# Self-attention reworked: plain fp32 probabilities and V in column halves, score matmuls in row halves, evacuation shared by the two engines

A Trainium2 kernel in raw Bass, reviewed for correctness before it was run.

## The reference

~~~python
import numpy as np
import jax
import jax.numpy as jnp
def _softmax(x, axis=-1):
    return jax.nn.softmax(x, axis=axis)
def _gelu(x):
    return jax.nn.gelu(x, approximate=True)
def _silu(x):
    return jax.nn.silu(x)
def _sigmoid(x):
    return jax.nn.sigmoid(x)
def _layernorm(x, axis=-1, eps=1e-05):
    m = jnp.mean(x, axis=axis, keepdims=True)
    v = jnp.var(x, axis=axis, keepdims=True)
    return (x - m) / jnp.sqrt(v + eps)
def _scatter_add(tgt, idx, src, axis=0):
    return tgt.at[idx].add(src)
def _segment_sum(src, seg, n):
    return jax.ops.segment_sum(src, seg, n)
kernel_name = 'mk_xattn_seq_d1_seqx_r4_9a088f'
def setup_inputs(seed: int=0):
    np.random.seed(seed)
    _w = jnp.asarray
    def _rec_inputs():
        import jax
        import jax.numpy as jnp
        _rk = jax.random.key(seed)
        x = 7.22e-05 + 1 * jax.random.normal(jax.random.fold_in(_rk, 1), (2, 1024, 256), jnp.float32)
        _lenS = 1024 - jax.random.randint(jax.random.fold_in(_rk, 7), (2,), 0, max(1, 1024 // 4) + 1, jnp.int32)
        _lenS2 = 64 - jax.random.randint(jax.random.fold_in(_rk, 8), (2,), 0, max(1, 64 // 4) + 1, jnp.int32)
        _ctx_768P = jax.random.normal(jax.random.fold_in(_rk, 11), (2, 16, 192), jnp.float32)
        _ctx_768c = jax.random.dirichlet(jax.random.fold_in(_rk, 511), 0.3 * jnp.ones((16,), jnp.float32), (2, 64))
        _ctx_768t = jnp.einsum('bsk,bkd->bsd', _ctx_768c, _ctx_768P)
        _ctx_768t = _ctx_768t * jax.lax.rsqrt(jnp.mean(jnp.square(_ctx_768t)) + 1e-12) * 0.953939
        ctx_768 = -0.00055796 + 0.999787 * (_ctx_768t + 0.3 * jax.random.normal(jax.random.fold_in(_rk, 611), (2, 64, 192), jnp.float32))
        return (x, ctx_768)
    x, ctx_768 = _rec_inputs()
    def _L0_xattn_setup():
        import jax, jax.numpy as jnp
        import numpy as np
        D_MODEL = 256
        D_COND = 192
        N_HEADS = 16
        D_HEAD = 64
        D_ATTN = N_HEADS * D_HEAD
        D_FF = 4 * D_MODEL
        def _layernorm(x, g, b, eps=1e-05):
            mu = jnp.mean(x, axis=-1, keepdims=True)
            var = jnp.var(x, axis=-1, keepdims=True)
            return (x - mu) * jax.lax.rsqrt(var + eps) * g + b
        def _attention(xq, xkv, wq, wk, wv, wo, bo):
            B, S, _ = xq.shape
            T = xkv.shape[1]
            q = (xq @ wq).reshape(B, S, N_HEADS, D_HEAD)
            k = (xkv @ wk).reshape(B, T, N_HEADS, D_HEAD)
            v = (xkv @ wv).reshape(B, T, N_HEADS, D_HEAD)
            scale = D_HEAD ** (-0.5)
            attn = jnp.einsum('bihd,bjhd->bhij', q, k) * scale
            attn = jax.nn.softmax(attn, axis=-1)
            out = jnp.einsum('bhij,bjhd->bihd', attn, v).reshape(B, S, D_ATTN)
            return out @ wo + bo
        key = jax.random.key(seed)
        ks = jax.random.split(key, 16)
        B, S, T = (8, 256, 64)
        n = jax.random.normal
        inp = {'x': n(ks[0], (B, S, D_MODEL), jnp.float32), 'cond_emb': n(ks[1], (B, T, D_COND), jnp.float32), 'ln1_g': jnp.ones((D_MODEL,), jnp.float32), 'ln1_b': jnp.zeros((D_MODEL,), jnp.float32), 'ln2_g': jnp.ones((D_MODEL,), jnp.float32), 'ln2_b': jnp.zeros((D_MODEL,), jnp.float32), 'ln3_g': jnp.ones((D_MODEL,), jnp.float32), 'ln3_b': jnp.zeros((D_MODEL,), jnp.float32), 'sa_wq': n(ks[2], (D_MODEL, D_ATTN), jnp.float32) * D_MODEL ** (-0.5), 'sa_wk': n(ks[3], (D_MODEL, D_ATTN), jnp.float32) * D_MODEL ** (-0.5), 'sa_wv': n(ks[4], (D_MODEL, D_ATTN), jnp.float32) * D_MODEL ** (-0.5), 'sa_wo': n(ks[5], (D_ATTN, D_MODEL), jnp.float32) * D_ATTN ** (-0.5), 'sa_bo': jnp.zeros((D_MODEL,), jnp.float32), 'ca_wq': n(ks[6], (D_MODEL, D_ATTN), jnp.float32) * D_MODEL ** (-0.5), 'ca_wk': n(ks[7], (D_COND, D_ATTN), jnp.float32) * D_COND ** (-0.5), 'ca_wv': n(ks[8], (D_COND, D_ATTN), jnp.float32) * D_COND ** (-0.5), 'ca_wo': n(ks[9], (D_ATTN, D_MODEL), jnp.float32) * D_ATTN ** (-0.5), 'ca_bo': jnp.zeros((D_MODEL,), jnp.float32), 'ff_w1': n(ks[10], (D_MODEL, 2 * D_FF), jnp.float32) * D_MODEL ** (-0.5), 'ff_b1': jnp.zeros((2 * D_FF,), jnp.float32), 'ff_w2': n(ks[11], (D_FF, D_MODEL), jnp.float32) * D_FF ** (-0.5), 'ff_b2': jnp.zeros((D_MODEL,), jnp.float32)}
        return inp
    _L0_xattn_all = _L0_xattn_setup()
    _L0_xattn_in = {k: v for k, v in _L0_xattn_all.items() if k in ('ln1_g', 'ln1_b', 'ln2_g', 'ln2_b', 'ln3_g', 'ln3_b', 'sa_wq', 'sa_wk', 'sa_wv', 'sa_wo', 'sa_bo', 'ca_wq', 'ca_wk', 'ca_wv', 'ca_wo', 'ca_bo', 'ff_w1', 'ff_b1', 'ff_w2', 'ff_b2')}
    del _L0_xattn_all
    return {'x': x, 'ctx_768': ctx_768, 'L0_xattn_ln1_g': _L0_xattn_in['ln1_g'], 'L0_xattn_ln1_b': _L0_xattn_in['ln1_b'], 'L0_xattn_ln2_g': _L0_xattn_in['ln2_g'], 'L0_xattn_ln2_b': _L0_xattn_in['ln2_b'], 'L0_xattn_ln3_g': _L0_xattn_in['ln3_g'], 'L0_xattn_ln3_b': _L0_xattn_in['ln3_b'], 'L0_xattn_sa_wq': _L0_xattn_in['sa_wq'], 'L0_xattn_sa_wk': _L0_xattn_in['sa_wk'], 'L0_xattn_sa_wv': _L0_xattn_in['sa_wv'], 'L0_xattn_sa_wo': _L0_xattn_in['sa_wo'], 'L0_xattn_sa_bo': _L0_xattn_in['sa_bo'], 'L0_xattn_ca_wq': _L0_xattn_in['ca_wq'], 'L0_xattn_ca_wk': _L0_xattn_in['ca_wk'], 'L0_xattn_ca_wv': _L0_xattn_in['ca_wv'], 'L0_xattn_ca_wo': _L0_xattn_in['ca_wo'], 'L0_xattn_ca_bo': _L0_xattn_in['ca_bo'], 'L0_xattn_ff_w1': _L0_xattn_in['ff_w1'], 'L0_xattn_ff_b1': _L0_xattn_in['ff_b1'], 'L0_xattn_ff_w2': _L0_xattn_in['ff_w2'], 'L0_xattn_ff_b2': _L0_xattn_in['ff_b2']}
def reference(x, ctx_768, L0_xattn_ln1_g, L0_xattn_ln1_b, L0_xattn_ln2_g, L0_xattn_ln2_b, L0_xattn_ln3_g, L0_xattn_ln3_b, L0_xattn_sa_wq, L0_xattn_sa_wk, L0_xattn_sa_wv, L0_xattn_sa_wo, L0_xattn_sa_bo, L0_xattn_ca_wq, L0_xattn_ca_wk, L0_xattn_ca_wv, L0_xattn_ca_wo, L0_xattn_ca_bo, L0_xattn_ff_w1, L0_xattn_ff_b1, L0_xattn_ff_w2, L0_xattn_ff_b2):
    import jax
    import jax.numpy as jnp
    def _L0_xattn_ref(x, cond_emb, ln1_g, ln1_b, ln2_g, ln2_b, ln3_g, ln3_b, sa_wq, sa_wk, sa_wv, sa_wo, sa_bo, ca_wq, ca_wk, ca_wv, ca_wo, ca_bo, ff_w1, ff_b1, ff_w2, ff_b2):
        import jax, jax.numpy as jnp
        import numpy as np
        D_MODEL = 256
        D_COND = 192
        N_HEADS = 16
        D_HEAD = 64
        D_ATTN = N_HEADS * D_HEAD
        D_FF = 4 * D_MODEL
        def _layernorm(x, g, b, eps=1e-05):
            mu = jnp.mean(x, axis=-1, keepdims=True)
            var = jnp.var(x, axis=-1, keepdims=True)
            return (x - mu) * jax.lax.rsqrt(var + eps) * g + b
        def _attention(xq, xkv, wq, wk, wv, wo, bo):
            B, S, _ = xq.shape
            T = xkv.shape[1]
            q = (xq @ wq).reshape(B, S, N_HEADS, D_HEAD)
            k = (xkv @ wk).reshape(B, T, N_HEADS, D_HEAD)
            v = (xkv @ wv).reshape(B, T, N_HEADS, D_HEAD)
            scale = D_HEAD ** (-0.5)
            attn = jnp.einsum('bihd,bjhd->bhij', q, k) * scale
            attn = jax.nn.softmax(attn, axis=-1)
            out = jnp.einsum('bhij,bjhd->bihd', attn, v).reshape(B, S, D_ATTN)
            return out @ wo + bo
        h = _layernorm(x, ln1_g, ln1_b)
        x = _attention(h, h, sa_wq, sa_wk, sa_wv, sa_wo, sa_bo) + x
        h = _layernorm(x, ln2_g, ln2_b)
        x = _attention(h, cond_emb, ca_wq, ca_wk, ca_wv, ca_wo, ca_bo) + x
        h = _layernorm(x, ln3_g, ln3_b)
        p = h @ ff_w1 + ff_b1
        a, gate = (p[..., :D_FF], p[..., D_FF:])
        h = a * jax.nn.gelu(gate, approximate=False) @ ff_w2 + ff_b2
        return h + x
    x = _L0_xattn_ref(x, ctx_768, L0_xattn_ln1_g, L0_xattn_ln1_b, L0_xattn_ln2_g, L0_xattn_ln2_b, L0_xattn_ln3_g, L0_xattn_ln3_b, L0_xattn_sa_wq, L0_xattn_sa_wk, L0_xattn_sa_wv, L0_xattn_sa_wo, L0_xattn_sa_bo, L0_xattn_ca_wq, L0_xattn_ca_wk, L0_xattn_ca_wv, L0_xattn_ca_wo, L0_xattn_ca_bo, L0_xattn_ff_w1, L0_xattn_ff_b1, L0_xattn_ff_w2, L0_xattn_ff_b2)
    return x
_drawn_inputs = setup_inputs
def setup_inputs(seed=0):
    import zlib
    import numpy as np
    out = dict(_drawn_inputs(seed))
    spreads = {'L0_xattn_ln1_g': (1.0, 0.2),
     'L0_xattn_ln1_b': (0.0, 0.1),
     'L0_xattn_ln2_g': (1.0, 0.2),
     'L0_xattn_ln2_b': (0.0, 0.338),
     'L0_xattn_ln3_g': (1.0, 0.2),
     'L0_xattn_ln3_b': (0.0, 0.1),
     'L0_xattn_sa_bo': (0.0, 0.1),
     'L0_xattn_ca_bo': (0.0, 0.1),
     'L0_xattn_ff_b1': (0.0, 0.1),
     'L0_xattn_ff_b2': (0.0, 0.1)}
    factors = {}
    for name, (base, spread) in spreads.items():
        noise = np.random.default_rng([zlib.crc32(name.encode()), seed]).standard_normal(out[name].shape)
        drawn = base * np.exp(spread * noise) if base else spread * noise
        out[name] = jnp.asarray(drawn.astype(out[name].dtype))
    for name, factor in factors.items():
        out[name] = (out[name] * factor).astype(out[name].dtype)
    return out
~~~

## The kernel before

This version passed the check below.

Parts that the change does not touch are left out, as marked.

~~~python
from contextlib import ExitStack
import concourse.bass as bass
from concourse import mybir
F32 = mybir.dt.float32
F32R = mybir.dt.float32r
ALU = mybir.AluOpType
ACT = mybir.ActivationFunctionType
AX = mybir.AxisListType.X
ds = bass.ds
P = 128
BANK = 512
EPS = 1e-5
def build_block(nc, x, cond, ln1_g, ln1_b, ln2_g, ln2_b, ln3_g, ln3_b, sa_wq, sa_wk, sa_wv, sa_wo, sa_bo,
                ca_wq, ca_wk, ca_wv, ca_wo, ca_bo, ff_w1, ff_b1, ff_w2, ff_b2, out):
    B, S, D = x.shape
    T, DC = cond.shape[1:]
    DA = sa_wq.shape[1]
    FF = ff_w2.shape[0]
    DH = 64
    NH = DA // DH
    NP = NH // 2
    NT = S // P
    KD = D // P
    NF = FF // P
    UP = 4
    NU = NP * UP
    UT = 4
    NPT = 4
    SCALE = float(DH) ** -0.5
    assert (B, S, D, T, DC, DA, FF) == (2, 1024, 256, 64, 192, 1024, 1024)
    with ExitStack() as ctx:
        def sb(name, shape, dt=F32):
            return ctx.enter_context(nc.sbuf_tensor(name, shape, dt))
        def sem(name):
            return ctx.enter_context(nc.semaphore(name))
        X = sb("X", [P, NT, D])
        hT = [sb("hT_hi", [P, KD, S], F32R), sb("hT_lo", [P, KD, S], F32R)]
        PR = sb("PR", [P, 2, UT, S])
        PT = [sb("PT_hi", [P, NPT, BANK], F32R), sb("PT_lo", [P, NPT, BANK], F32R)]
        QKT = sb("QKT", [P, 4, S], F32R)
        QKS = sb("QKS", [P, 6, S], F32R)
        VS = [sb(f"VS{h}", [P, NT, P], F32R) for h in range(2)]
        VX = sb("VX", [P, NT, P], F32R)
        WV_hi = sb("WV_hi", [P, KD, DA], F32R)
        OT = [sb("OT_hi", [P, BANK], F32R), sb("OT_lo", [P, BANK], F32R)]
        w_raw = sb("w_raw", [P, 2, KD, P])
        w_s = [sb("w_hi", [P, 2, KD, P], F32R), sb("w_lo", [P, 2, KD, P], F32R)]
        wo_raw = [sb(f"wo_raw{h}", [P, D]) for h in range(2)]
        wo_s = [[sb(f"wo_hi{h}", [P, D], F32R), sb(f"wo_lo{h}", [P, D], F32R)] for h in range(2)]
        W1 = [sb("W1_hi", [P, KD, 2 * FF], F32R), sb("W1_lo", [P, KD, 2 * FF], F32R)]
        W2 = [sb("W2_hi", [P, NF, D], F32R), sb("W2_lo", [P, NF, D], F32R)]
        ident = sb("ident", [P, P])
# ... lines 53 to 61 left out
        rs = sb("rs", [P, NT])
        nmax = sb("nmax", [P, 4])
        den = sb("den", [P, 2, UT])
        rden = sb("rden", [P, 2, UT])
        cmax = sb("cmax", [P, 2, NH])
        csum = sb("csum", [P, 2, NH])
        crec = sb("crec", [P, 2, NH])
        M_d = nc.dram_tensor("scratch_m", [2, B, P, KD, DA], F32, kind="Internal").ap()
        VW_d = nc.dram_tensor("scratch_vw", [2, B, P, NP, D], F32, kind="Internal").ap()
        V_d = nc.dram_tensor("scratch_v", [NH, P, NT, P], F32, kind="Internal").ap()
        SC = [ctx.enter_context(nc.psum_tensor(f"SC{i}", [P, 2 * BANK], F32)) for i in range(2)]
        TP = [ctx.enter_context(nc.psum_tensor(f"TP{i}", [P, BANK], F32)) for i in range(2)]
        PV = ctx.enter_context(nc.psum_tensor("PV", [P, BANK], F32))
        MISC = ctx.enter_context(nc.psum_tensor("MISC", [P, BANK], F32))
        prf = PR[:, :, :, :].rearrange("p a b n -> p (a b) n")
        z = PR[:, 0, 0:2, :].rearrange("p a n -> p (a n)").rearrange("p (t d) -> p t d", d=D)
        h32 = PR[:, 0, 2:4, :]
        wk_a, wk_b, wv_a, wv_b = prf[:, 0, :], prf[0:DC - P, 1, :], prf[:, 2, :], prf[0:DC - P, 3, :]
        kblk = prf[:, 4:6, :].rearrange("p a n -> p (a n)").rearrange("p (n b c) -> p n b c", n=NP, b=B)
        vblk = prf[:, 6:8, :].rearrange("p a n -> p (a n)").rearrange("p (n b c) -> p n b c", n=NP, b=B)
        caq = prf[:, 0:2, :]
        wqT = prf[:, 2:4, :].rearrange("p a n -> p (a n)").rearrange("p (n c) -> p n c", c=D)
        E = [PR[:, 1, i, :] for i in range(4)]
        G = [PR[:, 1, 2, i * BANK:(i + 1) * BANK] for i in range(2)]
        U32 = [PR[:, 1, 3, i * BANK:(i + 1) * BANK] for i in range(2)]
        XN = PR[:, 1, 0:2, :].rearrange("p a n -> p (a n)").rearrange("p (t d) -> p t d", d=D)
        HB = [[SC[0][:, 0:BANK], SC[0][:, BANK:2 * BANK]], [PV[:, :], MISC[:, :]]]
        WV = [WV_hi, QKS[:, 4:6, :]]
        vstage = [VS[0][:, :, :], VS[1][:, :, :], VX[:, :, :], QKS[:, 3, :].rearrange("p (k c) -> p k c", c=P)]
        VB = (MISC, PV, TP[0], TP[1])
        NV = 2 * NT
        Mx = [QKT[:, 0:2, :], QKT[:, 2:4, :]]
        vwf = QKS[:, 0:4, :].rearrange("p a n -> p (a n)").rearrange("p (l n d) -> p l n d", l=2, d=D)
        VWx = [vwf[:, 0], vwf[:, 1]]
        m_x = sem("m_x"); x_free = sem("x_free"); m_out = sem("m_out"); m_cst = sem("m_cst"); m_cnd = sem("m_cnd")
        m_kv = sem("m_kv"); m_caq = sem("m_caq"); m_cao = sem("m_cao"); m_scr = [sem(f"m_scr{i}") for i in range(4)]
        m_w = sem("m_w"); m_wo = [sem("m_wo0"), sem("m_wo1")]; m_f = [sem("m_f0"), sem("m_f1")]
        m_qk = [sem("m_qk0"), sem("m_qk1")]; m_q1 = [sem("m_q10"), sem("m_q11")]; m_v = [sem("m_v0"), sem("m_v1")]
        m_m = sem("m_m"); m_vw = sem("m_vw")
        waited = sem("waited")
# ... lines 102 to 107 left out
        s_sc = sem("s_sc"); d_max = sem("d_max"); a_exp = sem("a_exp"); d_rd = sem("d_rd")
        s_pt = sem("s_pt"); a_ph = sem("a_ph"); d_pl = sem("d_pl"); s_pv = sem("s_pv")
        a_oh = sem("a_oh"); d_ol = sem("d_ol"); s_op = sem("s_op"); d_x = sem("d_x")
        s_qkv = sem("s_qkv"); a_qkv = sem("a_qkv"); d_qkv = sem("d_qkv")
        p_wv = sem("p_wv"); s_v = sem("s_v"); a_v = sem("a_v"); d_v = sem("d_v"); m_vst = [sem(f"m_vst{i}") for i in range(4)]
        s_cs = sem("s_cs"); d_cm = sem("d_cm"); d_cs = sem("d_cs"); a_ce = sem("a_ce")
        d_csum = sem("d_csum"); d_cr = sem("d_cr"); s_ct = sem("s_ct"); a_ch = sem("a_ch"); d_cl = sem("d_cl")
        s_co = sem("s_co"); d_cx = sem("d_cx")
        s_ff = sem("s_ff"); a_g = sem("a_g"); d_u = sem("d_u"); a_uh = sem("a_uh"); d_ul = sem("d_ul")
        s_w2 = sem("s_w2"); d_fx = sem("d_fx")
        TERMS = [(0, 0), (0, 1), (1, 0)]
        PROJ = [("q", 0), ("k", 0), ("k", 1), ("q", 1)]
        NQ = len(PROJ)
        CHUNKS = 16
        def wait_apart(eng, signal, value):
            eng.wait_ge(signal, value)
            eng.sem_inc(waited, 1)
        block = ctx.enter_context(nc.Block())
        @block.sync
        def _(sp):
            def move(to, of, signal):
                sp.dma_start(to.bitcast(F32), of.bitcast(F32)).then_inc(signal, 16)
            def load_w(p):
                for m, w in enumerate((sa_wq, sa_wk)):
                    sp.dma_start(w_raw[:, m, :, :], w.rearrange("(k p) n -> p k n", p=P)[:, :, ds(p * P, P)])\
                      .then_inc(m_w, 16)
            def load_wo(h, p):
                for half in range(2):
                    sp.dma_start(wo_raw[h][64 * half:64 * half + 64, :], sa_wo[ds(p * P + 64 * h, 64), :])\
                      .then_inc(m_wo[h], 16)
            def place_q(h, half, signal):
                r, cols = slice(64 * h, 64 * h + 64), slice(half * BANK, (half + 1) * BANK)
                move(QKS[0:64, 3 * h, cols], QKT[r, 0, cols], signal)
                move(QKS[64:128, 3 * h, cols], QKT[r, 1, cols], signal)
            def place_k(h):
                r = slice(64 * h, 64 * h + 64)
                move(QKS[0:64, 3 * h + 1:3 * h + 3, :], QKT[r, 2:4, :], m_qk[h])
                move(QKS[64:128, 3 * h + 1:3 * h + 3, :], QKT[r, 2:4, :], m_qk[h])
            def load_v(h, p):
                move(VS[h][:, :, :], V_d[ds(2 * p + h, 1)].rearrange("a p k c -> p (a k) c"), m_v[h])
            cw = lambda w: (w[0:P, :], w[P:DC, :])
            def load_x(b):
                sp.dma_start(XN, x[ds(b, 1), :, :].rearrange("a (t p) d -> p (a t) d", p=P)).then_inc(m_x, 16)
            sp.dma_start(cnd[:, :], cond.rearrange("b t c -> (b t) c")).then_inc(m_cnd, 16)
            for dst, src in ((wk_a, cw(ca_wk)[0]), (wk_b, cw(ca_wk)[1]), (wv_a, cw(ca_wv)[0]), (wv_b, cw(ca_wv)[1])):
                sp.dma_start(dst, src).then_inc(m_kv, 16)
            sp.dma_start(X[:, :, :], ca_wo.rearrange("(n p) d -> p n d", p=P)).then_inc(m_cao, 16)
            for i, v in enumerate((sa_bo, ca_bo, ff_b2)):
                sp.dma_start(bias_row[:, i, :], v.rearrange("(a n) -> a n", a=1).broadcast_to([P, D])).then_inc(m_cst, 16)
            with nc.allow_non_contiguous_dma(reason="small vectors by feature"):
                for i, (g_, b_) in enumerate(((ln1_g, ln1_b), (ln2_g, ln2_b), (ln3_g, ln3_b))):
                    sp.dma_start(gb[:, i, 0, :], g_.rearrange("(k p) -> p k", p=P)).then_inc(m_cst, 16)
                    sp.dma_start(gb[:, i, 1, :], b_.rearrange("(k p) -> p k", p=P)).then_inc(m_cst, 16)
# ... lines 161 to 181 left out
            with sp.Fori(0, B) as b:
                def moves(p, first, last):
                    g, U0 = b * NP + p, b * NU + p * UP
                    if not last:
                        wait_apart(sp, p_w, g + 2)
                        load_w_next(p)
                    if not first:
                        wait_apart(sp, s_pv, NT * U0)
                        load_v(1, p)
                    wait_apart(sp, p_wo[1], g + 1)
# ... lines 192 to 203 left out
                    place_k(1)
                    place_q(1, 0, m_qk[1])
                    place_q(1, 1, m_q1[1])
                    wait_apart(sp, s_pv, NT * (U0 + 2))
                    load_v(0, p + 1)
                def load_w_next(p):
# ... lines 210 to 212 left out
                    nxt = p + 1
                    load_wo(h, nxt % NP if isinstance(nxt, int) else nxt)
                wait_apart(sp, p_w, b * NP + 1)
                load_w(1)
                wait_apart(sp, d_qkv, NQ * (b * NP) + NQ)
                place_k(0)
                place_q(0, 0, m_qk[0])
                place_q(0, 1, m_q1[0])
                for i in range(NV):
                    wait_apart(sp, d_v, b * NV + i + 1)
                    move(V_d[8 * (i % 2):8 * (i % 2) + 8, :, i // 2, :].rearrange("h p c -> p h c"), vstage[i % 4], m_vst[i % 4])
                for i in range(4):
                    wait_apart(sp, m_vst[i], 16 * (NV // 4) * (b + 1))
                load_v(0, 0)
                load_v(1, 0)
                place_k(1)
                place_q(1, 0, m_qk[1])
                place_q(1, 1, m_q1[1])
                moves(0, True, False)
                with sp.Fori(1, NP - 2) as p:
                    moves(p, False, False)
                moves(NP - 2, False, False)
                moves(NP - 1, False, True)
                for i in range(NPT):
                    sp.wait_ge(m_scr[i], 64 * (16 // NPT))
                for h in range(2):
                    wait_apart(sp, m_qk[h], 64 * (b + 1) * NP)
                    wait_apart(sp, m_q1[h], 32 * (b + 1) * NP)
                for l in range(2):
                    move(Mx[l], M_d[l, ds(b, 1)].rearrange("a p k n -> p (a k) n"), m_m)
                wait_apart(sp, s_sc, UT * NU * (b + 1))
                for l in range(2):
# ... lines 245 to 255 left out
        def _(pool):
# ... lines 257 to 295 left out
            with pool.Fori(0, B) as b:
# ... lines 297 to 334 left out
                for t in range(NT):
                    C = b * NT + t
                    pool.wait_ge(d_cr, C + 1)
                    e3 = E[t % 4].rearrange("p (h k) -> p h k", k=T)
                    nc.gpsimd.tensor_tensor(e3, e3, crec[:, t % 2, :].rearrange("p (h a) -> p h a", a=1)
                                            .to_broadcast([P, NH, T]), ALU.mult).then_inc(p_cn, 1)
                    if t == 2:
                        add_bias(1, 1)
# ... lines 343 to 351 left out
        def _(pe):
# ... lines 353 to 375 left out
            for i in range(16):
# ... lines 377 to 381 left out
                for a in range(2):
# ... lines 383 to 386 left out
                    else:
                        last = mm(o, vblk[:, i - 8, a, :], X[:, i - 8, :], start=True, stop=True)
                last.then_inc(s_pre, 1)
            def transpose_h(L, r):
# ... lines 391 to 396 left out
            with pe.Fori(0, B) as b:
                def project(n, bank):
                    kind, half = PROJ[n]
                    m = "qk".index(kind)
                    for c, (l, r) in enumerate(TERMS):
                        for k in range(KD):
                            last = mm(bank[:, :], w_s[l][:, m, k, :], hT[r][:, k, half * BANK:(half + 1) * BANK],
                                      start=(c == 0 and k == 0), stop=(c == 2 and k == KD - 1))
                    last.then_inc(s_qkv, 1)
                def scores(tau):
                    h, qt = tau // 8 % 2, tau % 8
                    for half in range(2):
                        for l in range(2):
                            last = mm(SC[tau % 2][:, half * BANK:(half + 1) * BANK], QKS[:, 3 * h, qt * P:(qt + 1) * P],
                                      QKS[:, 3 * h + 1 + l, half * BANK:(half + 1) * BANK], start=(l == 0), stop=(l == 1))
                    last.then_inc(s_sc, 1)
                def attend(U, s, j):
                    h = s // 2
                    pe.wait_ge(d_pl, NT * U + j + 1)
                    for l in range(2):
                        last = mm(PV[:, :], VS[h][:, j, :], PT[l][:, j % NPT, :], start=(j == 0 and l == 0),
                                  stop=(j == NT - 1 and l == 1))
                    last.then_inc(s_pv, 1)
                def project_out(U, h, k):
                    for i in (2 * k, 2 * k + 1):
                        for c, (l, r) in enumerate(TERMS):
                            last = mm(MISC[:, D * (i % 2):D * (i % 2) + D], OT[l][:, i * P:(i + 1) * P],
                                      wo_s[h][r][:, :], start=(c == 0), stop=(c == 2))
                    last.then_inc(s_op, 1)
                for r in range(2):
                    transpose_h(3 * b, r)
                pe.wait_ge(d_hl, 4 * (3 * b) + 4)
                pe.wait_ge(p_w, b * NP + 1)
                for n in range(NQ):
                    project(n, (MISC, PV, TP[0], TP[1])[n])
                pe.wait_ge(p_f, 4 + b * CHUNKS)
                for i in range(NV):
                    bank = VB[i % 4][:, :]
                    if i < 4:
                        pe.wait_ge(d_qkv, NQ * (b * NP) + i + 1)
                    else:
                        pe.wait_ge(d_v, b * NV + i - 3)
                    for c, (l, r) in enumerate(TERMS):
                        for k in range(KD):
                            last = mm(bank, hT[l][:, k, i // 2 * P:(i // 2 + 1) * P], WV[r][:, k, i % 2 * BANK:(i % 2 + 1) * BANK],
                                      start=(c == 0 and k == 0), stop=(c == 2 and k == KD - 1))
                    last.then_inc(s_v, 1)
                    if i >= 5 and i % 2 == 1:
                        tau = (i - 5) // 2
                        if tau == 0:
                            pe.wait_ge(m_qk[0], 64 * (b * NP + 1))
                        if tau == 4:
                            pe.wait_ge(m_q1[0], 32 * (b * NP + 1))
                        if tau >= 2:
                            pe.wait_ge(a_exp, UT * NU * b + tau - 1)
                        scores(tau)
                pe.wait_ge(d_v, NV * (b + 1))
                def pair(p, first, last):
                    g, U0 = b * NP + p, b * NU + p * UP
                    for s in range(UP):
                        U = U0 + s
                        for jj in range(NT // 2):
                            if jj == 0:
                                pe.wait_ge(a_exp, UT * U + UT)
                            for j in (2 * jj, 2 * jj + 1):
                                if not (first and s == 0 and j < 2):
                                    pe.wait_ge(d_pl, NT * U + j - 1)
                                for i in range(UT):
                                    tr = nc.tensor.transpose(TP[j % 2][:, i * P:(i + 1) * P],
                                                             PR[:, s % 2, i, j * P:(j + 1) * P], ident[:, :])
                                tr.then_inc(s_pt, 1)
                            if jj == 0 and not (first and s == 0):
                                attend(U - 1, (s - 1) % UP, NT - 2)
                                attend(U - 1, (s - 1) % UP, NT - 1)
                            if jj == 1:
                                if s % 2 == 0:
                                    pe.wait_ge(m_v[s // 2], 16 * (g + 1))
                                if not (first and s == 0):
                                    pe.wait_ge(d_ol, U)
                            if jj >= 1:
                                attend(U, s, 2 * jj - 2)
                                attend(U, s, 2 * jj - 1)
                            tau = UT * s + 6 + jj
                            if not (last and tau >= 16):
                                pe.wait_ge(a_exp, UT * U0 + tau - 1)
                                if tau in (8, 16):
                                    pe.wait_ge(m_qk[tau // 8 % 2], 64 * (g + tau // 8))
                                if tau in (12, 20) or first and tau == 6:
                                    pe.wait_ge(m_q1[tau // 8 % 2], 32 * (g + max(tau // 8, 1)))
# ... lines 486 to 510 left out
                UE = (b + 1) * NU
# ... lines 512 to 520 left out
                for t in range(NT + 3):
                    C = b * NT + t
# ... lines 523 to 571 left out
                for r in range(2):
                    pe.wait_ge(d_hl, 4 * L3 + 2 * r + 2)
                    for f in range(NF + 2):
                        F = b * 2 * NF + r * NF + f
# ... lines 576 to 590 left out
        def _(act):
            for i in range(16):
                bank = SC[i // 2 % 2][:, BANK * (i % 2):BANK * (i % 2 + 1)]
                act.wait_ge(s_pre, 10 + i)
                if i >= NPT:
                    act.wait_ge(m_scr[i % NPT], 64 * (i // NPT))
                nc.scalar.copy(PT[0][:, i % NPT, :], bank).then_inc(a_pre, 1)
            for i in range(NPT):
                act.wait_ge(m_scr[i], 64 * (16 // NPT))
            with act.Fori(0, B) as b:
                def root(L, r):
                    act.wait_ge(d_mv, NT * L + 4 * r + 4)
                    nc.scalar.activation(sd[:, 4 * r:4 * r + 4], mv[:, 4 * r:4 * r + 4, 1], ACT.Sqrt, bias=EPS)\
                        .then_inc(a_sd, 1)
                def split_h(L, r):
                    for k in range(2):
                        act.wait_ge(d_h, 4 * L + 2 * r + k + 1)
                        nc.scalar.copy(hT[0][:, k, r * BANK:(r + 1) * BANK], h32[:, k, r * BANK:(r + 1) * BANK]).then_inc(a_hh, 1)
                def split_qkv(g, n, bank):
                    kind, half = PROJ[n]
                    act.wait_ge(s_qkv, NQ * g + n + 1)
                    nc.scalar.mul(QKT[:, 2 * "qk".index(kind), half * BANK:(half + 1) * BANK], bank[:, :],
                                  SCALE if kind == "q" else 1.0).then_inc(a_qkv, 1)
                def exp(U0, tau):
                    u = tau // UT
                    act.wait_ge(d_max, UT * U0 + tau + 1)
                    nc.scalar.activation(PR[:, u % 2, tau % UT, :], SC[tau % 2][:, :], ACT.Exp,
                                         bias=nmax[:, tau % 4:tau % 4 + 1],
                                         accum_out=den[:, u % 2, tau % UT:tau % UT + 1]).then_inc(a_exp, 1)
                def split_out(U, first):
                    act.wait_ge(s_pv, NT * U + NT)
                    if not first:
                        act.wait_ge(s_op, 2 * U)
                    nc.scalar.copy(OT[0][:, :], PV[:, :]).then_inc(a_oh, 1)
                for step in (root, split_h):
                    for r in range(2):
                        step(3 * b, r)
                for n in range(NQ):
                    split_qkv(b * NP, n, (MISC, PV, TP[0], TP[1])[n])
                for i in range(NV):
                    act.wait_ge(s_v, b * NV + i + 1)
                    if i >= 4:
                        act.wait_ge(m_vst[i % 4], 16 * (b * (NV // 4) + i // 4))
                    nc.scalar.copy(vstage[i % 4][:, :, 0:DH],
                                   VB[i % 4][:, :].rearrange("p (h d) -> p h d", d=DH)).then_inc(a_v, 1)
                    if i >= 6 and i % 2 == 0:
                        if i == 14:
                            act.wait_ge(p_xb, 6 * b + 2)
                        exp(b * NU, (i - 6) // 2)
                def pair(p, first, last):
                    g, U0 = b * NP + p, b * NU + p * UP
                    for s in range(UP):
                        U = U0 + s
                        for jj in range(NT // 2):
                            if not last and ((s < 2 and jj == 1) or (1 <= s < 3 and jj == 0)):
                                n = 2 * s - 1 + jj
                                if n == 0:
                                    for h in range(2):
                                        act.wait_ge(m_qk[h], 64 * (g + 1))
                                        act.wait_ge(m_q1[h], 32 * (g + 1))
                                split_qkv(g + 1, n, MISC)
                            for j in (2 * jj, 2 * jj + 1):
                                act.wait_ge(s_pt, NT * U + j + 1)
                                if not (first and s == 0 and j < NPT):
                                    act.wait_ge(s_pv, NT * U + j - NPT + 1)
                                nc.scalar.copy(PT[0][:, j % NPT, :], TP[j % 2][:, :]).then_inc(a_ph, 1)
                            if jj == 0 and not (first and s == 0):
                                split_out(U - 1, first and s == 1)
                            tau = UT * s + 5 + jj
                            if not (last and tau >= 16):
                                if jj == 3:
                                    act.wait_ge(d_rd, U + 1)
                                exp(U0, tau)
                pair(0, True, False)
                with act.Fori(1, NP - 1) as p:
                    pair(p, False, False)
                pair(NP - 1, False, True)
                L2, L3 = 3 * b + 1, 3 * b + 2
                root(L2, 0)
                split_out((b + 1) * NU - 1, False)
                split_h(L2, 0)
                root(L2, 1)
                for t in range(NT + 3):
                    C = b * NT + t
                    if t < NT:
                        act.wait_ge(d_cs, C + 1)
                        nc.scalar.activation(E[t % 4], E[t % 4], ACT.Exp).then_inc(a_ce, 1)
                    if t == 1:
# ... lines 679 to 683 left out
                    if 2 <= t < NT + 2:
                        for k in range(2):
                            act.wait_ge(s_ct, 2 * (C - 2) + k + 1)
                            if t >= 4:
                                act.wait_ge(s_co, C - 3)
                            nc.scalar.copy(PT[0][:, (2 * (t - 2) + k) % NPT, :], TP[k][:, :]).then_inc(a_ch, 1)
                root(L3, 1)
                for r in range(2):
                    for f in range(NF + 1):
                        F = b * 2 * NF + r * NF + f
                        if f < NF:
                            act.wait_ge(s_ff, F + 1)
                            if r or f >= 2:
                                act.wait_ge(d_u, F - 1)
                            nc.scalar.activation(G[f % 2], SC[f % 2][:, 0:BANK], ACT.Gelu,
                                                 bias=b1[:, NF + f:NF + f + 1]).then_inc(a_g, 1)
                        if f >= 1:
                            act.wait_ge(d_u, F)
                            if r or f - 1 >= NPT:
                                act.wait_ge(s_w2, F - NPT)
                            nc.scalar.copy(PT[0][:, (f - 1) % NPT, :], U32[(f - 1) % 2]).then_inc(a_uh, 1)
                        if r == 0 and f == 1:
                            split_h(L3, 1)
        @block.vector
        def _(dve):
            V = nc.vector
# ... lines 710 to 723 left out
            for i in range(4):
                dve.wait_ge(s_pre, 6 + i)
                V.tensor_copy(wqT[:, 2 * i:2 * i + 2, :].rearrange("p n c -> p (n c)"),
                              (TP[0], TP[1], PV, MISC)[i][:, :]).then_inc(d_pre, 1)
            for i in range(16):
                bank = SC[i // 2 % 2][:, BANK * (i % 2):BANK * (i % 2 + 1)]
                dve.wait_ge(a_pre, i + 1)
                V.tensor_tensor(PT[1][:, i % NPT, :], bank, PT[0][:, i % NPT, :].bitcast(F32), sub).then_inc(d_pre, 1)
            with dve.Fori(0, B) as b:
                def stats(L, tiles, src):
# ... lines 734 to 738 left out
                def scale(L, r, src):
# ... lines 740 to 743 left out
                    for t in range(4 * r, 4 * r + 4):
                        V.tensor_scalar(z[:, t, :], src[:, t, :], mv[:, t, 0:1], rs[:, t:t + 1], sub, ALU.mult).then_inc(d_z, 1)
                def gain(L, r, i):
                    for k in range(2):
# ... lines 748 to 750 left out
                def split_h(L, r):
                    for k in range(2):
                        dve.wait_ge(a_hh, 4 * L + 2 * r + k + 1)
                        V.tensor_tensor(hT[1][:, k, r * BANK:(r + 1) * BANK], h32[:, k, r * BANK:(r + 1) * BANK],
                                        hT[0][:, k, r * BANK:(r + 1) * BANK].bitcast(F32), sub).then_inc(d_hl, 1)
                def split_qkv(g, n, bank):
                    kind, half = PROJ[n]
                    dve.wait_ge(a_qkv, NQ * g + n + 1)
                    m, cols = 2 * "qk".index(kind), slice(half * BANK, (half + 1) * BANK)
                    V.scalar_tensor_tensor(QKT[:, m + 1, cols], bank[:, :], SCALE if kind == "q" else 1.0,
                                           QKT[:, m, cols].bitcast(F32), ALU.mult, sub).then_inc(d_qkv, 1)
                def rowmax(U0, tau, fresh):
                    dve.wait_ge(s_sc, UT * U0 + tau + 1)
                    if not fresh:
                        dve.wait_ge(a_exp, UT * U0 + tau - 3)
                    V.tensor_reduce(nmax[:, tau % 4:tau % 4 + 1], SC[tau % 2][:, :], AX, ALU.max, negate=True).then_inc(d_max, 1)
                def split_out(U):
                    dve.wait_ge(a_oh, U + 1)
                    V.tensor_tensor(OT[1][:, :], PV[:, :], OT[0][:, :].bitcast(F32), sub).then_inc(d_ol, 1)
                def add_out(U, s, k):
                    dve.wait_ge(s_op, 2 * U + k + 1)
# ... lines 772 to 778 left out
                stats(3 * b, range(NT), XN)
                for r in range(2):
                    scale(3 * b, r, XN)
                for r in range(2):
                    gain(3 * b, r, 0)
                for r in range(2):
                    split_h(3 * b, r)
                for n in range(NQ):
                    split_qkv(b * NP, n, (MISC, PV, TP[0], TP[1])[n])
                for i in range(NV):
                    dve.wait_ge(a_v, b * NV + i + 1)
                    V.tensor_tensor(vstage[i % 4][:, :, DH:P],
                                    VB[i % 4][:, :].rearrange("p (h d) -> p h d", d=DH),
                                    vstage[i % 4][:, :, 0:DH].bitcast(F32), sub).then_inc(d_v, 1)
                    if i >= 5 and i % 2 == 1:
                        rowmax(b * NU, (i - 5) // 2, i < 13)
                dve.wait_ge(p_xb, 6 * b + 2)
                def pair(p, first, last):
                    g, U0 = b * NP + p, b * NU + p * UP
                    for s in range(UP):
                        U = U0 + s
                        for jj in range(NT // 2):
                            if not last and ((s < 2 and jj == 1) or (1 <= s < 3 and jj == 0)):
                                split_qkv(g + 1, 2 * s - 1 + jj, MISC)
                            if jj >= 2 and not (first and s == 0):
                                add_out(U - 1, (s - 1) % UP, jj - 2)
                            for j in (2 * jj, 2 * jj + 1):
                                dve.wait_ge(a_ph, NT * U + j + 1)
                                V.tensor_tensor(PT[1][:, j % NPT, :], TP[j % 2][:, :], PT[0][:, j % NPT, :].bitcast(F32),
                                                sub).then_inc(d_pl, 1)
                            if jj == 0:
                                if not (first and s == 0):
                                    split_out(U - 1)
                                dve.wait_ge(a_exp, UT * U + UT)
                                if not (first and s < 2):
                                    dve.wait_ge(d_x, 2 * U - 2)
                                V.reciprocal(rden[:, s % 2, :], den[:, s % 2, :]).then_inc(d_rd, 1)
                            tau = UT * s + 6 + jj
                            if not (last and tau >= 16):
                                rowmax(U0, tau, False)
                            if last and s == 3 and jj == 3:
                                dve.wait_ge(d_x, 2 * U)
                                stats(3 * b + 1, range(NT // 2), X)
# ... lines 822 to 834 left out
                for t in range(NT + 3):
                    C = b * NT + t
                    if t < NT:
# ... lines 838 to 842 left out
                        if t >= 4:
                            dve.wait_ge(s_ct, 2 * (C - 3))
                        V.tensor_tensor(E[t % 4].rearrange("p (h k) -> p h k", k=T), ps3, bc(cmax), sub).then_inc(d_cs, 1)
                    if t == 0:
                        scale(L2, 1, X)
# ... lines 848 to 855 left out
                    if 2 <= t < NT + 2:
                        for k in range(2):
                            dve.wait_ge(a_ch, 2 * (C - 2) + k + 1)
                            slot = (2 * (t - 2) + k) % NPT
                            V.tensor_tensor(PT[1][:, slot, :], TP[k][:, :], PT[0][:, slot, :].bitcast(F32), sub).then_inc(d_cl, 1)
                    if t == 1:
                        gain(L2, 1, 1)
# ... lines 863 to 871 left out
                    if t >= 3:
                        if t in (3, 3 + NT // 2):
                            dve.wait_ge(p_xb, 6 * b + 3 + t // 5)
                        dve.wait_ge(s_co, C - 2)
                        V.tensor_tensor(X[:, t - 3, :], (PV, MISC)[(t - 3) % 2][:, 0:D], X[:, t - 3, :], ALU.add).then_inc(d_cx, 1)
                dve.wait_ge(d_cx, NT * (b + 1))
                stats(L3, range(NT // 2, NT), X)
                scale(L3, 1, X)
                for r in range(2):
                    for f in range(NF + 1):
                        F = b * 2 * NF + r * NF + f
# ... lines 883 to 888 left out
                        if f >= 1:
                            dve.wait_ge(a_uh, F)
                            V.tensor_tensor(PT[1][:, (f - 1) % NPT, :], U32[(f - 1) % 2],
                                            PT[0][:, (f - 1) % NPT, :].bitcast(F32), sub).then_inc(d_ul, 1)
                        if r == 0 and f == 1:
                            gain(L3, 1, 2)
# ... lines 895 to 897 left out
                    for i in range(2):
                        xs = X[:, 4 * r + 2 * i:4 * r + 2 * i + 2, :].rearrange("p t d -> p (t d)")
                        V.tensor_tensor(xs, ((TP[0], TP[1]), (PV, MISC))[r][i][:, :], xs, ALU.add).then_inc(d_fx, 1)
_INS = ['x', 'ctx_768'] + ['L0_xattn_' + n for n in (
    'ln1_g', 'ln1_b', 'ln2_g', 'ln2_b', 'ln3_g', 'ln3_b', 'sa_wq', 'sa_wk', 'sa_wv', 'sa_wo', 'sa_bo',
    'ca_wq', 'ca_wk', 'ca_wv', 'ca_wo', 'ca_bo', 'ff_w1', 'ff_b1', 'ff_w2', 'ff_b2')]
_OUTS = [((2, 1024, 256), 'float32')]
def kernel(**inputs):
# ... lines 906 to 911 left out
    for name in _INS:
        a = _np.ascontiguousarray(inputs[name])
        arrays[f"in_{name}_dram"] = a
        args.append(nc.dram_tensor(f"in_{name}_dram", a.shape, _mybir.dt.from_np(a.dtype), kind="ExternalInput").ap())
    for i, (shape, dtype) in enumerate(_OUTS):
        dt = _mybir.dt.from_np(_np.dtype(dtype))
        args.append(nc.dram_tensor(f"out_{i}_dram", shape, dt, kind="ExternalOutput").ap())
# ... lines 919 to 923 left out
~~~

## The change

The change shortens the self-attention inner loop. Scores use three hi/lo terms with a contraction of 64, half of the keys on each half of the PE rows. The probabilities-times-V product drops its hi/lo split for plain fp32, with even and odd key blocks accumulating in the two partition halves of `PV`, which the duplicated output weights later add together. Each transposed block and each V projection tile is now evacuated once, even ones by ScalarE and odd ones by VectorE, and the V staging moves into the idle half of `PR`.

~~~diff
--- before.py
+++ after.py
@@ -38,10 +38,10 @@
         PR = sb("PR", [P, 2, UT, S])
         PT = [sb("PT_hi", [P, NPT, BANK], F32R), sb("PT_lo", [P, NPT, BANK], F32R)]
         QKT = sb("QKT", [P, 4, S], F32R)
         QKS = sb("QKS", [P, 6, S], F32R)
-        VS = [sb(f"VS{h}", [P, NT, P], F32R) for h in range(2)]
-        VX = sb("VX", [P, NT, P], F32R)
+        VS = [sb(f"VS{h}", [P, NT, DH]) for h in range(2)]
+        PTF = sb("PTF", [P, NPT, BANK])
         WV_hi = sb("WV_hi", [P, KD, DA], F32R)
         OT = [sb("OT_hi", [P, BANK], F32R), sb("OT_lo", [P, BANK], F32R)]
         w_raw = sb("w_raw", [P, 2, KD, P])
         w_s = [sb("w_hi", [P, 2, KD, P], F32R), sb("w_lo", [P, 2, KD, P], F32R)]
@@ -67,9 +67,9 @@
         csum = sb("csum", [P, 2, NH])
         crec = sb("crec", [P, 2, NH])
         M_d = nc.dram_tensor("scratch_m", [2, B, P, KD, DA], F32, kind="Internal").ap()
         VW_d = nc.dram_tensor("scratch_vw", [2, B, P, NP, D], F32, kind="Internal").ap()
-        V_d = nc.dram_tensor("scratch_v", [NH, P, NT, P], F32, kind="Internal").ap()
+        V_d = nc.dram_tensor("scratch_v", [NH, P, NT, DH], F32, kind="Internal").ap()
         SC = [ctx.enter_context(nc.psum_tensor(f"SC{i}", [P, 2 * BANK], F32)) for i in range(2)]
         TP = [ctx.enter_context(nc.psum_tensor(f"TP{i}", [P, BANK], F32)) for i in range(2)]
         PV = ctx.enter_context(nc.psum_tensor("PV", [P, BANK], F32))
         MISC = ctx.enter_context(nc.psum_tensor("MISC", [P, BANK], F32))
@@ -86,9 +86,9 @@
         U32 = [PR[:, 1, 3, i * BANK:(i + 1) * BANK] for i in range(2)]
         XN = PR[:, 1, 0:2, :].rearrange("p a n -> p (a n)").rearrange("p (t d) -> p t d", d=D)
         HB = [[SC[0][:, 0:BANK], SC[0][:, BANK:2 * BANK]], [PV[:, :], MISC[:, :]]]
         WV = [WV_hi, QKS[:, 4:6, :]]
-        vstage = [VS[0][:, :, :], VS[1][:, :, :], VX[:, :, :], QKS[:, 3, :].rearrange("p (k c) -> p k c", c=P)]
+        vstage = [PR[:, 1, 2 + i // 2, BANK * (i % 2):BANK * (i % 2 + 1)].rearrange("p (h d) -> p h d", d=DH) for i in range(4)]
         VB = (MISC, PV, TP[0], TP[1])
         NV = 2 * NT
         Mx = [QKT[:, 0:2, :], QKT[:, 2:4, :]]
         vwf = QKS[:, 0:4, :].rearrange("p a n -> p (a n)").rearrange("p (l n d) -> p l n d", l=2, d=D)
@@ -115,8 +115,11 @@
         s_co = sem("s_co"); d_cx = sem("d_cx")
         s_ff = sem("s_ff"); a_g = sem("a_g"); d_u = sem("d_u"); a_uh = sem("a_uh"); d_ul = sem("d_ul")
         s_w2 = sem("s_w2"); d_fx = sem("d_fx")
         TERMS = [(0, 0), (0, 1), (1, 0)]
+        SIDES = [slice(0, 64), slice(64, P)]
+        QS = [QKS[:, 3 * h:3 * h + 2, :] for h in range(2)]
+        KS = [QKS[:, 3 * h + 2, :].rearrange("p (l n) -> p l n", l=2) for h in range(2)]
         PROJ = [("q", 0), ("k", 0), ("k", 1), ("q", 1)]
         NQ = len(PROJ)
         CHUNKS = 16
         def wait_apart(eng, signal, value):
@@ -136,16 +139,16 @@
                     sp.dma_start(wo_raw[h][64 * half:64 * half + 64, :], sa_wo[ds(p * P + 64 * h, 64), :])\
                       .then_inc(m_wo[h], 16)
             def place_q(h, half, signal):
                 r, cols = slice(64 * h, 64 * h + 64), slice(half * BANK, (half + 1) * BANK)
-                move(QKS[0:64, 3 * h, cols], QKT[r, 0, cols], signal)
-                move(QKS[64:128, 3 * h, cols], QKT[r, 1, cols], signal)
+                for side in SIDES:
+                    move(QS[h][side, :, cols], QKT[r, 0:2, cols], signal)
             def place_k(h):
                 r = slice(64 * h, 64 * h + 64)
-                move(QKS[0:64, 3 * h + 1:3 * h + 3, :], QKT[r, 2:4, :], m_qk[h])
-                move(QKS[64:128, 3 * h + 1:3 * h + 3, :], QKT[r, 2:4, :], m_qk[h])
+                for half, side in enumerate(SIDES):
+                    move(KS[h][side, :, :], QKT[r, 2:4, half * BANK:(half + 1) * BANK], m_qk[h])
             def load_v(h, p):
-                move(VS[h][:, :, :], V_d[ds(2 * p + h, 1)].rearrange("a p k c -> p (a k) c"), m_v[h])
+                sp.dma_start(VS[h][:, :, :], V_d[ds(2 * p + h, 1)].rearrange("a p k c -> p (a k) c")).then_inc(m_v[h], 16)
             cw = lambda w: (w[0:P, :], w[P:DC, :])
             def load_x(b):
                 sp.dma_start(XN, x[ds(b, 1), :, :].rearrange("a (t p) d -> p (a t) d", p=P)).then_inc(m_x, 16)
             sp.dma_start(cnd[:, :], cond.rearrange("b t c -> (b t) c")).then_inc(m_cnd, 16)
@@ -218,10 +221,11 @@
                 place_k(0)
                 place_q(0, 0, m_qk[0])
                 place_q(0, 1, m_q1[0])
                 for i in range(NV):
-                    wait_apart(sp, d_v, b * NV + i + 1)
-                    move(V_d[8 * (i % 2):8 * (i % 2) + 8, :, i // 2, :].rearrange("h p c -> p h c"), vstage[i % 4], m_vst[i % 4])
+                    wait_apart(sp, (a_v, d_v)[i % 2], b * (NV // 2) + i // 2 + 1)
+                    sp.dma_start(V_d[8 * (i % 2):8 * (i % 2) + 8, :, i // 2, :].rearrange("h p c -> p h c"), vstage[i % 4])\
+                      .then_inc(m_vst[i % 4], 16)
                 for i in range(4):
                     wait_apart(sp, m_vst[i], 16 * (NV // 4) * (b + 1))
                 load_v(0, 0)
                 load_v(1, 0)
@@ -404,20 +408,18 @@
                                       start=(c == 0 and k == 0), stop=(c == 2 and k == KD - 1))
                     last.then_inc(s_qkv, 1)
                 def scores(tau):
                     h, qt = tau // 8 % 2, tau % 8
-                    for half in range(2):
-                        for l in range(2):
-                            last = mm(SC[tau % 2][:, half * BANK:(half + 1) * BANK], QKS[:, 3 * h, qt * P:(qt + 1) * P],
-                                      QKS[:, 3 * h + 1 + l, half * BANK:(half + 1) * BANK], start=(l == 0), stop=(l == 1))
+                    for c, (l, r) in enumerate(TERMS):
+                        for half, side in enumerate(SIDES):
+                            last = mm(SC[tau % 2][:, half * BANK:(half + 1) * BANK], QS[h][side, l, qt * P:(qt + 1) * P],
+                                      KS[h][side, r, :], start=(c == 0), stop=(c == 2))
                     last.then_inc(s_sc, 1)
                 def attend(U, s, j):
-                    h = s // 2
-                    pe.wait_ge(d_pl, NT * U + j + 1)
-                    for l in range(2):
-                        last = mm(PV[:, :], VS[h][:, j, :], PT[l][:, j % NPT, :], start=(j == 0 and l == 0),
-                                  stop=(j == NT - 1 and l == 1))
-                    last.then_inc(s_pv, 1)
+                    side = slice(DH * (j % 2), DH * (j % 2) + DH)
+                    pe.wait_ge((a_ph, d_pl)[j % 2], NT // 2 * U + j // 2 + 1)
+                    mm(PV[side, :], VS[s // 2][:, j, :], PTF[:, j % NPT, :], start=(j < 2), stop=(j >= NT - 2))\
+                        .then_inc(s_pv, 1)
                 def project_out(U, h, k):
                     for i in (2 * k, 2 * k + 1):
                         for c, (l, r) in enumerate(TERMS):
                             last = mm(MISC[:, D * (i % 2):D * (i % 2) + D], OT[l][:, i * P:(i + 1) * P],
@@ -434,9 +436,9 @@
                     bank = VB[i % 4][:, :]
                     if i < 4:
                         pe.wait_ge(d_qkv, NQ * (b * NP) + i + 1)
                     else:
-                        pe.wait_ge(d_v, b * NV + i - 3)
+                        pe.wait_ge((a_v, d_v)[i % 2], b * (NV // 2) + i // 2 - 1)
                     for c, (l, r) in enumerate(TERMS):
                         for k in range(KD):
                             last = mm(bank, hT[l][:, k, i // 2 * P:(i // 2 + 1) * P], WV[r][:, k, i % 2 * BANK:(i % 2 + 1) * BANK],
                                       start=(c == 0 and k == 0), stop=(c == 2 and k == KD - 1))
@@ -449,9 +451,10 @@
                             pe.wait_ge(m_q1[0], 32 * (b * NP + 1))
                         if tau >= 2:
                             pe.wait_ge(a_exp, UT * NU * b + tau - 1)
                         scores(tau)
-                pe.wait_ge(d_v, NV * (b + 1))
+                pe.wait_ge(a_v, NV // 2 * (b + 1))
+                pe.wait_ge(d_v, NV // 2 * (b + 1))
                 def pair(p, first, last):
                     g, U0 = b * NP + p, b * NU + p * UP
                     for s in range(UP):
                         U = U0 + s
@@ -459,9 +462,9 @@
                             if jj == 0:
                                 pe.wait_ge(a_exp, UT * U + UT)
                             for j in (2 * jj, 2 * jj + 1):
                                 if not (first and s == 0 and j < 2):
-                                    pe.wait_ge(d_pl, NT * U + j - 1)
+                                    pe.wait_ge((a_ph, d_pl)[j % 2], NT // 2 * U + j // 2)
                                 for i in range(UT):
                                     tr = nc.tensor.transpose(TP[j % 2][:, i * P:(i + 1) * P],
                                                              PR[:, s % 2, i, j * P:(j + 1) * P], ident[:, :])
                                 tr.then_inc(s_pt, 1)
@@ -627,14 +630,15 @@
                         step(3 * b, r)
                 for n in range(NQ):
                     split_qkv(b * NP, n, (MISC, PV, TP[0], TP[1])[n])
                 for i in range(NV):
+                    if i % 2 == 1:
+                        continue
                     act.wait_ge(s_v, b * NV + i + 1)
                     if i >= 4:
                         act.wait_ge(m_vst[i % 4], 16 * (b * (NV // 4) + i // 4))
-                    nc.scalar.copy(vstage[i % 4][:, :, 0:DH],
-                                   VB[i % 4][:, :].rearrange("p (h d) -> p h d", d=DH)).then_inc(a_v, 1)
-                    if i >= 6 and i % 2 == 0:
+                    nc.scalar.copy(vstage[i % 4], VB[i % 4][:, :].rearrange("p (h d) -> p h d", d=DH)).then_inc(a_v, 1)
+                    if i >= 6:
                         if i == 14:
                             act.wait_ge(p_xb, 6 * b + 2)
                         exp(b * NU, (i - 6) // 2)
                 def pair(p, first, last):
@@ -648,19 +652,23 @@
                                     for h in range(2):
                                         act.wait_ge(m_qk[h], 64 * (g + 1))
                                         act.wait_ge(m_q1[h], 32 * (g + 1))
                                 split_qkv(g + 1, n, MISC)
-                            for j in (2 * jj, 2 * jj + 1):
-                                act.wait_ge(s_pt, NT * U + j + 1)
-                                if not (first and s == 0 and j < NPT):
-                                    act.wait_ge(s_pv, NT * U + j - NPT + 1)
-                                nc.scalar.copy(PT[0][:, j % NPT, :], TP[j % 2][:, :]).then_inc(a_ph, 1)
+                            j = 2 * jj
+                            act.wait_ge(s_pt, NT * U + j + 1)
+                            if not (first and s == 0 and j < NPT):
+                                act.wait_ge(s_pv, NT * U + j - NPT + 1)
+                            nc.scalar.copy(PTF[:, j % NPT, :], TP[0][:, :]).then_inc(a_ph, 1)
                             if jj == 0 and not (first and s == 0):
                                 split_out(U - 1, first and s == 1)
                             tau = UT * s + 5 + jj
                             if not (last and tau >= 16):
                                 if jj == 3:
                                     act.wait_ge(d_rd, U + 1)
+                                    act.wait_ge(s_pt, NT * U + NT)
+                                if first and tau == 6:
+                                    for i in range(4):
+                                        act.wait_ge(m_vst[i], 16 * (NV // 4) * (b + 1))
                                 exp(U0, tau)
                 pair(0, True, False)
                 with act.Fori(1, NP - 1) as p:
                     pair(p, False, False)
@@ -784,14 +792,14 @@
                 for r in range(2):
                     split_h(3 * b, r)
                 for n in range(NQ):
                     split_qkv(b * NP, n, (MISC, PV, TP[0], TP[1])[n])
-                for i in range(NV):
-                    dve.wait_ge(a_v, b * NV + i + 1)
-                    V.tensor_tensor(vstage[i % 4][:, :, DH:P],
-                                    VB[i % 4][:, :].rearrange("p (h d) -> p h d", d=DH),
-                                    vstage[i % 4][:, :, 0:DH].bitcast(F32), sub).then_inc(d_v, 1)
-                    if i >= 5 and i % 2 == 1:
+                for i in range(1, NV, 2):
+                    dve.wait_ge(s_v, b * NV + i + 1)
+                    if i >= 4:
+                        dve.wait_ge(m_vst[i % 4], 16 * (b * (NV // 4) + i // 4))
+                    V.tensor_copy(vstage[i % 4], VB[i % 4][:, :].rearrange("p (h d) -> p h d", d=DH)).then_inc(d_v, 1)
+                    if i >= 5:
                         rowmax(b * NU, (i - 5) // 2, i < 13)
                 dve.wait_ge(p_xb, 6 * b + 2)
                 def pair(p, first, last):
                     g, U0 = b * NP + p, b * NU + p * UP
@@ -801,12 +809,13 @@
                             if not last and ((s < 2 and jj == 1) or (1 <= s < 3 and jj == 0)):
                                 split_qkv(g + 1, 2 * s - 1 + jj, MISC)
                             if jj >= 2 and not (first and s == 0):
                                 add_out(U - 1, (s - 1) % UP, jj - 2)
-                            for j in (2 * jj, 2 * jj + 1):
-                                dve.wait_ge(a_ph, NT * U + j + 1)
-                                V.tensor_tensor(PT[1][:, j % NPT, :], TP[j % 2][:, :], PT[0][:, j % NPT, :].bitcast(F32),
-                                                sub).then_inc(d_pl, 1)
+                            j = 2 * jj + 1
+                            dve.wait_ge(s_pt, NT * U + j + 1)
+                            if not (first and s == 0 and j < NPT):
+                                dve.wait_ge(s_pv, NT * U + j - NPT + 1)
+                            V.tensor_copy(PTF[:, j % NPT, :], TP[1][:, :]).then_inc(d_pl, 1)
                             if jj == 0:
                                 if not (first and s == 0):
                                     split_out(U - 1)
                                 dve.wait_ge(a_exp, UT * U + UT)
~~~

## The check

The check is the build for the chip, then a run in the instruction-level simulator with its race detector on. The run must end, and the outputs must be finite and agree with the reference within bounds. The ways it can end:

A. it passes
B. a data race: two accesses to the same memory (SBUF, PSUM or DRAM) that nothing orders, a PSUM bank conflict among them
C. a semaphore race: a wait that different increments can meet, or an increment or clear that is not ordered with a wait and can change what the wait sees
D. deadlock or hang: instructions wait on each other for ever, whether the build finds the cycle, the simulator stops, or the run times out
E. NaN or inf turns up in an output or on the way
F. wrong values: finite, but they differ from the reference by more than the check allows
G. a read of memory that was never written or still holds another tile's data, or an access out of bounds
H. the build refuses the kernel: no space, an operand or instruction that the hardware rules do not allow, or a check of the builder such as low-precision accumulation
I. the chip stops the program with an error

## The review, before the run

**Staging in `PR` (first risk).** `vstage` covers `PR[:, 1, 2:4]`, which is also `vblk`, `E[2:4]`, `G`, `U32` and the target of `exp` tau 6 and 7.
- Earlier users: the V copies wait on `s_v`. PE signals that after its `vblk` matmuls, and in trip 1 after hT, which follows the whole FFN. ScalarE and VectorE have also already waited on `d_u` and `a_uh` for G and U32.
- Later users: the V loop runs `exp` only for tau 0 to 4, and tau 5 writes `PR[:,1,1]`. Tau 6 is guarded by `act.wait_ge(m_vst[i], 16 * (NV // 4) * (b + 1))`. Each slot gets four stores per trip, so 64(b+1) is exact.
- Slot reuse: both engines wait `m_vst[i % 4]` from i = 4, so one store per semaphore is in flight.

**Split counters.** `a_v` and `d_v` now gain 8 per trip each.
- The store waits for `i // 2 + 1`.
- PE reuses a bank at `i // 2 - 1`, which is the copy of tile i-4.
- The exit waits need 8(b+1) of both.
- `a_ph` and `d_pl` gain 4 per unit. The transpose of j needs 4U + j//2, the copy of j-2. `attend` needs one more, the copy of j itself. Across a unit boundary, 4U is exactly j = 6 or 7 of the previous unit.

**`PTF` reuse.** Both engines wait `s_pv` ≥ 8U + j - 3, which is attend j-4. Attends still issue in j order with one increment each. Even and odd slots never cross engines.

**Dropped transitive ordering.** ScalarE no longer handles j = 7, yet at jj = 3 its `exp` overwrites the `PR` unit being transposed. The new `act.wait_ge(s_pt, NT * U + NT)` restores that order. The next three exps follow it in program order. VectorE sees j = 7 itself before writing `z`, `h32` or `E`. Later use of `TP` is covered because the last two attends wait on both counters.

**Progress.** At (s, 3) ScalarE needs PE's transpose 7, which needs VectorE's copy 5 from (s, 2). That copy needs attend 1 from (s, 1). PE's scores there need only exps from earlier steps. No cycle found. In the V loop, `exp(0)` needs `rowmax(0)`, which needs `scores(0)` after i = 5; PE's later bank waits sit behind copies issued before or after that exp without a loop.

**Q/K placement.** `place_q` still makes two moves per half and `place_k` two, so 64 and 32 per pair hold. `QS` takes slots 3h and 3h+1 by query columns; `KS` takes 3h+2. The write hazards match the old ones: Q by query half, K by all scores of the head. `QKS[:, 4:6]` stays free for the low part of WV until all V stores complete.

**PE tiles and PSUM.** In `scores`, side 0 always writes the first bank of `SC` and side 1 the second, so its two row tiles never share a bank. In `PV`, j = 0 and j = 1 both start a group in one bank, on partitions 0-63 and 64-127. The Trainium skill's PSUM page gives a zero region of bank by written quadrants, so neither start clears the other. Both halves are written fully before `split_out`. Matmuls complete in issue order, so the one `s_sc` increment covers both halves.

**Layout, space, numerics.** `V_d` is [head, p, tile, 64]; store and load agree. SBUF is unchanged: 12 KiB per partition before, 4 + 8 KiB after. Row duplication in `wo_raw` adds the even and odd partial sums, as it formerly added V's high and low parts. Dropping lo·lo from the scores is far below tolerance, and the PV product is plain fp32.

**Least trusted.** `mm(PV[side, :], ...)` comes first: an fp32 matmul into a column tile at partition 64, with two interleaved groups in one bank, beside float32r operands at row 64. It depends on the builder deriving the tile position and the simulator clearing bits by quadrant. Next come lines not shown that might still wait on `d_v`, `a_v`, `d_pl` or `a_ph` with the old counts.

Chances: A 80%, B 5%, C 1%, D 4%, E 1%, F 3%, G 1%, H 4%, I 1%.

Forecast: A

## The result

The version passed the check. It also gave the right result on a Trainium2 chip.

## Which parts matter

Each of these was run through the same check:

- the change without its part at lines 222 to 438 (from `wait_apart(sp, d_v, b * NV + i + 1)`) of the kernel before: was refused by the build ("AssertionError: matmul output partition dimension mismatch: expected 64 (lhsT free dimension), but got 128 /   line 354, in build_block: @block.tensor /   line 511, in _: pair(0, True, False)")
- the change without its part at lines 631 to 656 (from `act.wait_ge(s_v, b * NV + i + 1)`) of the kernel before: failed with a data race ("PsumBankConflict: PSUM bank conflict (core 0): Activation READ(PV) and the earlier DVE READ(PV) both use PSUM bank 6, partitions 0-31, and nothing orders them: the earlier instruction is DVE instruction #69 and engine Activation is only synchronized with DVE instructions through #66. Two engines may not access one 2048-byte PSUM bank within the same 32-partition quadrant at the same time, reads included and whether or not their bytes overlap (here partitions 0-127 on DVE and 0-127 on Activation): the bank is one single-ported RAM per partition and the ha")
- the change without its part at lines 663 to 808 (from `exp(U0, tau)`) of the kernel before: was refused by the build ("IndexError: slice (Some(64), Some(128), None) for dimension 2 is out of range [0, 64] for [128, 8, 64] /   line 923, in kernel: build_block(nc, *args) /   line 711, in build_block: @block.vector")

## Why

The risk is dropped order. Before, VectorE followed ScalarE through every tile and block, so one VectorE count implied both. Now even items belong to ScalarE and odd ones to VectorE, and each implied order has to be shown again.

**Banks by parity.** `VB = (MISC, PV, TP[0], TP[1])` with `i % 4` gives ScalarE `MISC` and `TP[0]`, VectorE `PV` and `TP[1]`. In the pair loop ScalarE reads `TP[0]` and VectorE `TP[1]`. The run without lines 631 to 656 leaves ScalarE copying every tile while VectorE already copies the odd ones on `s_v`. It failed with `PsumBankConflict` on `PV`, read by both. That fits the odd-tile bank and shows that ScalarE's half of the split is required.

**Leaving the V loop.** ScalarE's order at the end is copy 12, `exp` 3, copy 14, `exp` 4. Copy 14 reads `TP[0]`, the target of the first transpose, whose wait is skipped for `first and s == 0 and j < 2`. The wait `a_exp, UT * U + UT` asks for four exps in trip 0 and so covers copy 12 but not copy 14. `pe.wait_ge(a_v, NV // 2 * (b + 1))` asks for eight copies and covers it. Keeping only the `d_v` wait would have left that pair open (not run).

**Transposes against `exp`.** At `jj == 3`, tau is 4s + 8, unit s + 2, which is the `PR` plane still being transposed. ScalarE now waits itself only for block 6. `act.wait_ge(s_pt, NT * U + NT)` restores block 7. Leaving it out would let the write pass the last transpose (not run).

**Staging in `PR`.** Slots 0 and 1 lie in `PR[:, 1, 2]`, slots 2 and 3 in `PR[:, 1, 3]`, the targets of tau 6 and 7. Each slot gets four stores a trip, so the wait for 64(b + 1) is exact. A second path exists: in the same step, before `exp` 6, ScalarE waits on `m_qk[1]` ahead of `split_qkv`, and SP issues `place_k(1)` only after all four `m_vst` waits. Whether the explicit wait is needed by itself was not run.

**Counters.** Each engine adds 4 per unit. `attend` asks for 4U + j//2 + 1, the copy of j. The transpose asks for 4U + j//2, the copy of j-2 in the same bank. `PTF` reuse asks `s_pv` for 8U + j - 3, which is attend j-4.

**PE tiles.** In `scores`, side 0 writes the first bank of `SC` and side 1 the second, so no bank is shared between row tiles. In `attend`, even and odd blocks start separate groups in `PV` on partitions 0-63 and 64-127. By the Trainium skill's PSUM page a first matmul clears its bank only on the quadrants that it writes. Groups split inside one quadrant would have lost partial sums. `wo_raw` holds the same 64 rows in both halves, so the output projection adds the even and odd sums.

**Shapes belong together.** Without lines 222 to 438 the old `attend` met the 64-column `VS` and the build refused it (expected 64, got 128). Without lines 663 to 808 the old `vstage[i % 4][:, :, DH:P]` ran past a tile of 64 columns. These two stopped at the build, so they say nothing about the waits in the same parts.

**Not settled.** No run removed a single wait, so the necessity of each rests on the code. The orders on `MISC` between projections and `add_out` sit partly in lines left out. The numeric margin is not shown.

## On a chip

The simulator's pass leaves open whether silicon keeps the two `PV` groups and the row tiles apart; the Trainium skill's PSUM page says a wrong clear of the bits gives wrong numbers and no error. This version also gave the right result on a Trainium2 chip, which speaks for both points; how many runs that covers is not shown.

## The review in hindsight

The forecast was right. What decided it was the section "Dropped transitive ordering", which asked what ScalarE no longer waits for and found the new `s_pt` wait, together with the counter arithmetic for `a_ph`, `d_pl` and `s_pv`. The quadrant argument for `PV` also held.

Two places are thin. For the exit of the V loop it says "the exit waits need 8(b+1) of both" and does not show why the `a_v` wait matters; counting copy 14 after `exp` 3 would have shown it as the only shown wait that orders that copy before the first transpose into `TP[0]`. The sentence "PE's later bank waits sit behind copies issued before or after that exp without a loop" asserts progress in the V loop without tracing it. The split by parity is noted for the `PTF` slots but not for the banks of `VB`, where one of the runs shows it to be required.

## What to carry to other kernels

When two engines that took turns on every item are changed to take alternate items, list every wait that relied on one engine's count implying the other's, and give each its own wait with a fresh count. Check that parity also gives each engine its own PSUM banks: a leftover read by the second engine was enough for a bank conflict here. Interleaved accumulation groups in one bank that each begin with `start=True` should lie in different 32-partition quadrants.
